# A change to a kernel

A Trainium2 kernel in raw Bass. Each change is traced through the code before it is run; then its result is given, and at the end why.

## The inputs

The reference program's inputs, by name, type and shape:

~~~text
L0_attn_x: float32 [4, 1024, 256]
L0_attn_c_attn_w: float32 [768, 256]
L0_attn_c_attn_b: float32 [768]
L0_attn_q2l_w: float32 [32, 16]
L0_attn_q2l_b: float32 [32]
L0_attn_kv2l_w: float32 [32, 16]
L0_attn_kv2l_b: float32 [32]
L0_attn_l2o_w: float32 [16, 32]
L0_attn_l2o_b: float32 [16]
L0_attn_wqk_w: float32 [32, 32]
L0_attn_wqk_b: float32 [32]
L0_attn_cproj_w: float32 [256, 256]
L0_attn_cproj_b: float32 [256]
L0_ffn_w_qkv: float32 [256, 768]
L0_ffn_w_o: float32 [256, 256]
L0_ffn_g1: float32 [256]
L0_ffn_b1: float32 [256]
L0_ffn_wg: float32 [256, 8]
L0_ffn_w1: float32 [8, 256, 1024]
L0_ffn_bb1: float32 [8, 1024]
L0_ffn_w2: float32 [8, 1024, 256]
L0_ffn_bb2: float32 [8, 256]
L0_ffn_g2: float32 [256]
L0_ffn_b2: float32 [256]
~~~

## The kernel

This version passes the check below. Parts that the changes do not touch are left out, as marked.

~~~python
from contextlib import ExitStack
import concourse.bass as bass
from concourse import mybir
import numpy as np
F32 = mybir.dt.float32
F32R = mybir.dt.float32r
BF16 = mybir.dt.bfloat16
FP16 = mybir.dt.float16
U32 = mybir.dt.uint32
ALU = mybir.AluOpType
ACT = mybir.ActivationFunctionType
AX = mybir.AxisListType
P = 128
B, T, C = 4, 1024, 256
H, HD, L = 16, 16, 32
NH = B * H
E, F = 8, 1024
CC = C // P
CH = 512
NT = CH // P
KB = T // P
TT = B * T // P
# ... lines 23 to 25 left out
PACKS = {
    "latent": dict(
# ... lines 28 to 35 left out
        wv=CC * C,
# ... lines 37 to 44 left out
    "block": dict(
# ... lines 46 to 51 left out
        before=P,
# ... lines 53 to 69 left out
def attention_constants(i):
# ... lines 71 to 88 left out
    return {
# ... lines 90 to 97 left out
        "wv": w[2 * C:].T.reshape(CC, P, C).transpose(1, 0, 2),
# ... lines 99 to 105 left out
def block_constants(i):
    chunks = lambda a: a.reshape(CC, P, -1).transpose(1, 0, 2)
    f = lambda n: i["L0_ffn_" + n]
    out = {
        "wqkv2": chunks(f("w_qkv")), "wo2": chunks(f("w_o")), "wg": chunks(f("wg")),
        "ident": np.eye(P, dtype=np.float32), "eps": np.full((P, 1), EPS, np.float32),
        "before": np.triu(np.ones((P, P), np.float32), 1), "ones": np.ones((P, P), np.float32),
# ... lines 113 to 118 left out
    return np.stack([np.cos(angle), np.sin(angle)], 1).astype(np.float32)
def over_chunks(eng, chunk):
    for half in range(2):
        chunk(0, half, half == 0)
# ... lines 123 to 128 stand in the diff
    def sbuf(self, name, shape, dt=F32):
        return self.ctx.enter_context(self.nc.sbuf_tensor(name, shape, dt))
    def psum(self, name, shape, dt=F32):
        return self.ctx.enter_context(self.nc.psum_tensor(name, shape, dt))
# ... lines 133 to 139 left out
def compose_weights(nc, t, packed, cst, rope_dram, rope, wlat, blat, wout, cout):
# ... lines 141 to 149 left out
    with nc.Block() as block:
# ... lines 151 to 156 left out
        def _(pe):
            pe.wait_ge(loaded, 48)
            step = 0
            for w in range(2):
                for g in range(2):
                    if step >= 2:
                        pe.wait_ge(moved, step - 1)
                    for cc in range(CC):
                        last = nc.tensor.matmul(ps[step % 2][:, cc * C:(cc + 1) * C], rows[w][:, g, cc * P:(cc + 1) * P],
                                                to_latent[w].rearrange("p e m -> p (e m)"), start=True, stop=True)
                    last.then_inc(made, 1)
                    step += 1
            pe.wait_ge(moved, step - 1)
# ... lines 170 to 174 left out
            step += 1
            for hg in range(4):
                pe.wait_ge(moved, step - 1)
                nc.tensor.matmul(ps[step % 2][:, 0:C], l2o[:, hg, :], cproj[:, hg // 2, :], start=True, stop=True).then_inc(made, 1)
                step += 1
            pe.wait_ge(moved, step)
            for g in range(2):
# ... lines 182 to 184 left out
                step += 1
            pe.wait_ge(moved, step - 1)
# ... lines 187 to 192 left out
        def _(dve):
            step = 0
            for w in range(2):
                for g in range(2):
                    dve.wait_ge(made, step + 1)
                    nc.vector.tensor_copy(wlat[:, :, w, :, g, :],
                                          ps[step % 2][:, :].rearrange("p (c e m) -> p c e m", c=CC, e=2)).then_inc(moved, 1)
                    step += 1
            dve.wait_ge(made, step + 1)
# ... lines 202 to 206 left out
            step += 1
            for hg in range(4):
                dve.wait_ge(made, step + 1)
                nc.vector.tensor_copy(t1[:, hg, :], ps[step % 2][:, 0:C]).then_inc(moved, 1)
                step += 1
            for g in range(2):
                dve.wait_ge(made, step + 1)
                nc.vector.tensor_copy(wout[:, g, :], ps[g][:, 0:C]).then_inc(moved, 1)
                step += 1
            dve.wait_ge(made, step + 1)
            nc.vector.tensor_tensor(cout[:, :], ps[0][:, 0:C], c("cproj_bias"), ALU.add).then_inc(moved, 1)
def latent_projections(nc, t, x, cst, rope, wlat, blat, qk, vs):
    ps_t = [t.psum(f"lp_t{n}", [P, CH]) for n in range(2)]
    ps_pair = [[t.psum(f"lp_pair{n}{e}", [P, CH]) for e in range(2)] for n in range(2)]
# ... lines 221 to 227 stand in the diff
    rstd = t.sbuf("lp_rstd", [P, NT])
    prod = t.sbuf("lp_prod", [P, 4, CH])
    rot = t.sbuf("lp_rot", [P, 2, 2, CH])
    out = t.sbuf("lp_out", [P, 4, 2, 2, CH], F32R)
# ... lines 232 to 234 left out
    xn_ready, turned, xT_ready = (t.sem("lp_" + n) for n in ("xn_ready", "turned", "xT_ready"))
    pair_ready, products, rot_ready, q_ready = (t.sem("lp_" + n) for n in ("pair_ready", "products", "rot_ready", "q_ready"))
    hi_ready, lo_ready, v_ready, v_used, zeroed = (t.sem("lp_" + n) for n in ("hi_ready", "lo_ready", "v_ready", "v_used", "zeroed"))
    out_left = [t.sem(f"lp_out_left{r}") for r in range(4)]
# ... lines 239 to 241 left out
    wv = const(cst, "wv").rearrange("p (c n) -> p c n", c=CC)
    bv = const(cst, "bv").rearrange("p (h d) -> p h d", h=H)
    xt = x.rearrange("b (s j p) c -> (b s) p j c", s=2, p=P)
    chunks = 2 * B
    with nc.Block() as block:
        @block.sync
        def _(sp):
            for half in range(2):
                sp.dma_start(xc[:, half], xt[half]).then_inc(x_in[half], 16)
            def chunk(b, half, more):
                ck = 2 * b + half
                if more:
                    sp.wait_ge(xn_ready, NT * (ck + 1))
                    sp.dma_start(xc[:, half], xt[bass.ds(ck + 2, 1)].rearrange("a p j c -> p (a j) c")).then_inc(x_in[half], 16)
                for r in range(4):
                    w, g = r // 2, r % 2
                    sp.wait_ge(lo_ready, 2 * (4 * ck + r + 1))
                    for hl in range(2):
                        for e in range(2):
                            dst = qk[w][hl][bass.ds(b * H + g * 8, 8), e * HD:(e + 1) * HD, half * CH:(half + 1) * CH]
                            sp.dma_start(dst, out[:, r, hl, e, :].bitcast(F32)).then_inc(out_left[r], 16)
                sp.wait_ge(v_used, NT * (ck + 1))
                for j in range(NT):
                    kb = half * NT + j
                    dst = vs[bass.ds(b * H, H), :, kb * 2 * HD:(kb + 1) * 2 * HD].rearrange("h p e -> p h e")
                    sp.dma_start(dst, vt[:, j]).then_inc(v_left, 16)
            with sp.Fori(0, B - 1) as b:
                for half in range(2):
                    chunk(b, half, True)
            for half in range(2):
                chunk(B - 1, half, False)
            for r in range(4):
                sp.wait_ge(out_left[r], 16 * 4 * chunks)
            sp.wait_ge(v_left, 16 * NT * chunks)
        @block.vector
# ... lines 277 to 283 stand in the diff
                    nc.vector.bn_stats(stats[:, j], xc[:, half, j, :]).then_inc(stats_done, 1)
                dve.wait_ge(stats_done, NT * (ck + 1))
                nc.vector.memset(std[:, :], 0.0)
                for j in range(NT):
                    nc.vector.bn_aggr(mv[:, j], stats[:, j]).then_inc(var_ready, 1)
                dve.wait_ge(std_ready, ck + 1)
                nc.vector.reciprocal(rstd[:, :], std[:, :]).then_inc(rstd_ready, 1)
                dve.wait_ge(rstd_ready, ck + 1)
                if not first:
                    dve.wait_ge(turned, CC * ck)
# ... lines 294 to 301 stand in the diff
                        nc.vector.scalar_tensor_tensor(out=prod[:, k], in0=ps_pair[r % 2][e][:, :], scalar=blat[:, w, e, g:g + 1],
                                                       in1=table, op0=ALU.add, op1=ALU.mult).then_inc(products, 1)
                    dve.wait_ge(products, 4 * (n + 1))
                    nc.vector.tensor_tensor(rot[:, r % 2, 0], prod[:, 0], prod[:, 1], ALU.subtract).then_inc(rot_ready, 1)
                    nc.vector.tensor_tensor(rot[:, r % 2, 1], prod[:, 2], prod[:, 3], ALU.add).then_inc(rot_ready, 1)
                    dve.wait_ge(hi_ready, 2 * (n + 1))
# ... lines 308 to 316 left out
                    dve.wait_ge(zeroed, 2)
                else:
                    dve.wait_ge(v_left, 16 * NT * ck)
                for j in range(NT):
# ... lines 321 to 340 stand in the diff
                        act.wait_ge(rot_ready, 2 * (n + 1))
                    if not first:
                        act.wait_ge(out_left[r], 64 * ck)
                    for e in range(2):
                        if w == 0:
                            ins = nc.scalar.activation(out[:, r, 0, e, :], ps_q[e][:, :], ACT.Identity, bias=wqk_bias[:, e:e + 1])
# ... lines 347 to 364 stand in the diff
                    if not (first and r < 2):
# ... lines 366 to 372 stand in the diff
                    n = 4 * ck + r
                    pe.wait_ge(rot_ready, 2 * (n + 1))
                    if r == 1:
                        pe.wait_ge(lo_ready, 2 * n)
                    elif not first:
                        pe.wait_ge(lo_ready, 2 * (n - 2))
                    for o in range(2):
                        for e in range(2):
                            last = nc.tensor.matmul(ps_q[o][:, :], wqk[:, o, e, :], rot[:, r % 2, e], start=(e == 0), stop=(e == 1))
                    last.then_inc(q_ready, 1)
                pair(0)
                pair(1)
# ... lines 385 to 398 stand in the diff
    ps_p = [t.psum(f"mi_p{n}", [P, CH]) for n in range(4)]
    oc = t.sbuf("mi_o", [P, 2, NT, C])
    xc = t.sbuf("mi_x", [P, 2, NT, C])
    oT = t.sbuf("mi_oT", [P, CC, CH])
    nT = t.sbuf("mi_nT", [P, CC, CH])
# ... lines 404 to 411 left out
    out = t.sbuf("mi_out", [P, 4, 2, CH], F32R)
    vt = t.sbuf("mi_v", [P, NT, H, 2 * HD])
    names = ("turned", "oT_ready", "y_ready", "y_used", "nT_ready", "n_turned", "p_ready", "hi_ready", "lo_ready", "v_ready", "v_used",
             "yn_ready", "x1_ready", "n1_ready", "zeroed")
    turned, oT_ready, y_ready, y_used, nT_ready, n_turned, p_ready, hi_ready, lo_ready, v_ready, v_used, yn_ready, x1_ready, \
# ... lines 417 to 419 left out
    out_left = [t.sem(f"mi_out_left{r}") for r in range(4)]
# ... lines 421 to 427 left out
    chunks = 2 * B
    HG = H // 4
    with nc.Block() as block:
        @block.sync
        def _(sp):
# ... lines 433 to 439 left out
            def chunk(b, half, more):
                ck = 2 * b + half
                sp.wait_ge(x1_ready, ck + 1)
                if more:
                    load(b + 1, half)
                sp.dma_start(x1t[bass.ds(ck, 1)].rearrange("a p j c -> p (a j) c"), x1c[:, :, :]).then_inc(x1_left, 16)
                sp.wait_ge(n1_ready, NT * (ck + 1))
                sp.dma_start(n1t[bass.ds(ck, 1)].rearrange("a p j c -> p (a j) c"), n1c[:, :, :]).then_inc(n1_left, 16)
                for r in range(4):
                    w, g = r // 2, r % 2
                    sp.wait_ge(lo_ready, 4 * ck + r + 1)
                    for hl in range(2):
                        dst = qk[w][hl][bass.ds(b * H + g * 8, 8), 0:HD, half * CH:(half + 1) * CH]
                        sp.dma_start(dst, out[:, r, hl, :].bitcast(F32)).then_inc(out_left[r], 16)
                sp.wait_ge(v_used, 2 * (ck + 1))
                for j in range(NT):
                    kb = half * NT + j
                    dst = vs[bass.ds(b * H, H), :, kb * 2 * HD:(kb + 1) * 2 * HD].rearrange("h p e -> p h e")
                    sp.dma_start(dst, vt[:, j]).then_inc(v_left, 16)
            with sp.Fori(0, B - 1) as b:
                for half in range(2):
                    chunk(b, half, True)
            for half in range(2):
                chunk(B - 1, half, False)
            for r in range(4):
                sp.wait_ge(out_left[r], 16 * 2 * chunks)
# ... lines 466 to 469 left out
        def _(dve):
            nc.vector.memset(vt[:, :, :, HD + 1:], 0.0).then_inc(zeroed, 1)
            nc.vector.memset(vt[:, :, :, HD:HD + 1], 1.0).then_inc(zeroed, 1)
            def norm(ck, k, src, dst, ready):
# ... lines 474 to 478 left out
                    nc.vector.bn_aggr(mv[:, k, j], stats[:, k, j]).then_inc(var_ready[k], 1)
                dve.wait_ge(std_ready[k], ck + 1)
                nc.vector.reciprocal(rstd[:, k, :], std[:, k, :]).then_inc(rstd_ready[k], 1)
# ... lines 482 to 488 stand in the diff
                    nc.vector.tensor_tensor(y[:, 2 * k:2 * k + 2], ps_y[k][:, :].rearrange("p (j n) -> p j n", j=2),
                                            cout[:, :].unsqueeze(1).to_broadcast([P, 2, C]), ALU.add).then_inc(y_used, 1)
                dve.wait_ge(y_used, 2 * (ck + 1))
                norm(ck, 0, y, yn, yn_ready)
                dve.wait_ge(yn_ready, NT * (ck + 1))
                dve.wait_ge(x_in[half], 16 * (b + 1))
                if not first:
                    dve.wait_ge(x1_left, 16 * ck)
                nc.vector.tensor_tensor(x1c[:, :, :], xc[:, half], yn[:, :, :], ALU.add).then_inc(x1_ready, 1)
                dve.wait_ge(x1_ready, ck + 1)
# ... lines 499 to 504 stand in the diff
                    nc.vector.tensor_tensor(out[:, r, 1, :], ps_p[r][:, :], out[:, r, 0, :].bitcast(F32), ALU.subtract).then_inc(lo_ready, 1)
                if first:
                    dve.wait_ge(zeroed, 2)
                else:
                    dve.wait_ge(v_left, 16 * NT * ck)
                for k in range(2):
# ... lines 511 to 539 stand in the diff
                for cc in range(CC):
# ... lines 541 to 578 stand in the diff
    ps_l = t.psum("af_l", [P, NT, E])
    oc = t.sbuf("af_o", [P, 2, NT, C])
    nc1 = t.sbuf("af_n", [P, 2, NT, C])
    oT = t.sbuf("af_oT", [P, CC, CH])
    hT = t.sbuf("af_hT", [P, CC, CH])
# ... lines 584 to 591 left out
    names = ("turned", "oT_ready", "y_ready", "y_used", "stats_done", "var_ready", "std_ready", "rstd_ready", "yn_ready", "yg_ready",
             "h_ready", "h_turned", "hT_ready", "l_ready", "l_used")
    turned, oT_ready, y_ready, y_used, stats_done, var_ready, std_ready, rstd_ready, yn_ready, yg_ready, h_ready, h_turned, hT_ready, \
# ... lines 595 to 603 left out
    with nc.Block() as block:
        @block.sync
        def _(sp):
# ... lines 607 to 613 left out
            def chunk(b, half, more):
                ck = 2 * b + half
                sp.wait_ge(h_ready, ck + 1)
                if more:
                    load(b + 1, half)
                sp.dma_start(ht[bass.ds(ck, 1)].rearrange("a p j c -> p (a j) c"), hc[:, half]).then_inc(h_left[half], 16)
            with sp.Fori(0, B - 1) as b:
                for half in range(2):
                    chunk(b, half, True)
            for half in range(2):
                chunk(B - 1, half, False)
# ... lines 625 to 631 stand in the diff
                    dve.wait_ge(y_ready, 2 * ck + k + 1)
                    nc.vector.tensor_tensor(y[:, 2 * k:2 * k + 2], ps_y[k][:, :].rearrange("p (j n) -> p j n", j=2),
                                            nc1[:, half, 2 * k:2 * k + 2], ALU.add).then_inc(y_used, 1)
                dve.wait_ge(y_used, 2 * (ck + 1))
                for j in range(NT):
                    nc.vector.bn_stats(stats[:, j], y[:, j, :]).then_inc(stats_done, 1)
                dve.wait_ge(stats_done, NT * (ck + 1))
                nc.vector.memset(std[:, :], 0.0)
                for j in range(NT):
                    nc.vector.bn_aggr(mv[:, j], stats[:, j]).then_inc(var_ready, 1)
                dve.wait_ge(std_ready, ck + 1)
                nc.vector.reciprocal(rstd[:, :], std[:, :]).then_inc(rstd_ready, 1)
                dve.wait_ge(rstd_ready, ck + 1)
                for j in range(NT):
                    nc.vector.tensor_scalar(yn[:, j], y[:, j], mv[:, j, 0:1], rstd[:, j:j + 1], ALU.subtract, ALU.mult).then_inc(yn_ready, 1)
# ... lines 647 to 678 stand in the diff
                    last.then_inc(turned, 1)
                pe.wait_ge(oT_ready, CC * (ck + 1))
                if not first:
                    pe.wait_ge(y_used, 2 * ck)
                for j in range(NT):
                    for cc in range(CC):
                        last = nc.tensor.matmul(ps_y[j // 2][:, (j % 2) * C:(j % 2 + 1) * C], oT[:, cc, j * P:(j + 1) * P], wo[:, cc, :],
# ... lines 686 to 691 stand in the diff
                        last = nc.tensor.transpose(ps_t[cc][:, j * P:(j + 1) * P], hc[:, half, j, cc * P:(cc + 1) * P], ident)
                    last.then_inc(h_turned, 1)
                pe.wait_ge(hT_ready, CC * (ck + 1))
                if not first:
                    pe.wait_ge(l_used, ck)
                for j in range(NT):
# ... lines 698 to 704 stand in the diff
    index = t.sbuf("ro_index", [P, TT, 8], U32)
    chosen = t.sbuf("ro_chosen", [P, TT, 2])
    onehot = t.sbuf("ro_onehot", [P, TT, 2, E])
    count = t.sbuf("ro_count", [P, TT, E])
# ... lines 709 to 723 left out
    step, gap_ready, egap_ready, counted, ranked, zeroed, filled = (
        t.sem("ro_" + n) for n in ("step", "gap_ready", "egap_ready", "counted", "ranked", "zeroed", "filled"))
    with nc.Block() as block:
# ... lines 727 to 740 left out
        def _(pe):
            pe.wait_ge(counted, 1)
            flat = count[:, :, :].rearrange("p t e -> p (t e)")
            nc.tensor.matmul(ps[:, 0].rearrange("p t e -> p (t e)"), const(cst, "before"), flat, start=True, stop=True)
            nc.tensor.matmul(ps[:, 1].rearrange("p t e -> p (t e)"), const(cst, "ones"), flat, start=True, stop=True).then_inc(ranked, 1)
        @block.vector
        def _(dve):
            done = 0
            def link(ins):
                nonlocal done
                done += 1
                ins.then_inc(step, 1)
                dve.wait_ge(step, done)
# ... lines 754 to 800 left out
def scatter_rows(nc, t, h, place, xs):
# ... lines 802 to 805 left out
    with nc.Block() as block:
        @block.sync
        def _(sp):
            for n in range(RINGS):
                sp.dma_start(rows[n][:, :], ht[n]).then_inc(h_in[n], 16)
            with sp.Fori(1, TT // RINGS) as k:
# ... lines 812 to 823 left out
def split_expert_weights(nc, t, w1, w2, w1s, w2s, bb_dram, bb):
# ... lines 825 to 830 left out
    with nc.Block() as block:
        @block.sync
        def _(sp):
            for dst, src_bb in zip(bb, bb_dram):
                sp.dma_start(dst[:, :, :], src_bb).then_inc(bb_in, 16)
# ... lines 836 to 842 left out
        def _(act):
            for e in range(E):
                for w, pair in enumerate((w1s, w2s)):
                    act.wait_ge(w_in[w][e % 2], 16 * (e // 2 + 1))
                    nc.scalar.copy(pair[0][:, e].rearrange("p a b -> p (a b)"), stage[w][e % 2][:, :]).then_inc(hi, 1)
        @block.vector
        def _(dve):
            for e in range(E):
                for w, pair in enumerate((w1s, w2s)):
                    dve.wait_ge(hi, 2 * e + w + 1)
                    nc.vector.tensor_tensor(pair[1][:, e].rearrange("p a b -> p (a b)"), stage[w][e % 2][:, :],
                                            pair[0][:, e].rearrange("p a b -> p (a b)"), ALU.subtract).then_inc(lo, 1)
def experts(nc, t, cst, xs, ys, tile_expert, bb, w1s, w2s):
# ... lines 856 to 870 left out
    turned, xh_ready, xl_ready, h_ready, gelu_ready, ah_ready, al_ready, y_ready, y_used = (
        t.sem("ex_" + n) for n in ("turned", "xh_ready", "xl_ready", "h_ready", "gelu_ready", "ah_ready", "al_ready", "y_ready", "y_used"))
# ... lines 873 to 876 left out
    def over_pairs(eng, step):
        for par in range(2):
            step(0, par, par == 0)
        with eng.Fori(1, PAIRS) as k:
            for par in range(2):
                step(k, par, False)
    def expert_of(eng, tile):
        return eng.value_load(tile_expert[0:1, bass.ds(tile, 1)] if not isinstance(tile, int) else tile_expert[0:1, tile:tile + 1],
                              min_val=0, max_val=E - 1)
    with nc.Block() as block:
        @block.sync
        def _(sp):
            for par in range(2):
                sp.dma_start(xc[:, par], xst[par]).then_inc(x_in[par], 16)
            def load(k, par):
                sp.wait_ge(turned, 2 * k + par + 1)
                sp.dma_start(xc[:, par], row(xst[bass.ds(2 * (k + 1) + par, 1)])).then_inc(x_in[par], 16)
            def store(k, par):
                sp.wait_ge(y_used, 2 * k + par + 1)
# ... lines 896 to 898 left out
            with sp.Fori(1, PAIRS - 1) as k:
# ... lines 900 to 908 left out
        def _(pe):
            def turn(k, par, first):
# ... lines 911 to 916 left out
                last.then_inc(turned, 1)
# ... lines 918 to 932 left out
            def second_product(k, par, first):
                i = 2 * k + par
                e = expert_of(pe, i)
                if not first:
                    pe.wait_ge(y_used, i - 1)
# ... lines 938 to 955 left out
            with pe.Fori(1, PAIRS - 1) as k:
# ... lines 957 to 966 left out
        def _(act):
            def step(k, par, first):
                i = 2 * k + par
                act.wait_ge(turned, i + 1)
                if not (isinstance(k, int) and k == 0):
                    act.wait_ge(h_ready, 2 * (i - 1))
                nc.scalar.copy(xh[:, par], ps_x[:, :, :]).then_inc(xh_ready, 1)
# ... lines 974 to 984 left out
            step(0, 0, True)
            step(0, 1, True)
            gelu(0, 0, True)
            step(1, 0, False)
            gelu(0, 1, True)
            step(1, 1, False)
            with act.Fori(1, PAIRS - 1) as k:
                gelu(k, 0, False)
                step(k + 1, 0, False)
                gelu(k, 1, False)
                step(k + 1, 1, False)
# ... lines 996 to 998 left out
        def _(dve):
# ... lines 1000 to 1013 left out
            def add_bias(k, par, first):
# ... lines 1015 to 1019 left out
                nc.vector.tensor_tensor(yc[:, par], ps_y[par][:, :], bb2[:, bass.ds(e, 1), :].rearrange("p a n -> p (a n)"),
                                        ALU.add).then_inc(y_used, 1)
# ... lines 1022 to 1030 left out
            with dve.Fori(1, PAIRS - 1) as k:
# ... lines 1032 to 1040 left out
def combine(nc, t, cst, weight, place, ys, h, x1, out):
# ... lines 1042 to 1056 left out
    part_ready, sum_ready, n_ready, gained_ready, v_ready, vn_ready, ready = (
        t.sem("co_" + n) for n in ("part_ready", "sum_ready", "n_ready", "gained_ready", "v_ready", "vn_ready", "ready"))
# ... lines 1059 to 1063 left out
    chunks = 2 * B
    with nc.Block() as block:
# ... lines 1066 to 1075 left out
        def _(sp):
# ... lines 1077 to 1079 left out
            def chunk(b, half, more):
                ck = 2 * b + half
                sp.wait_ge(ready, ck + 1)
                sp.dma_start(one(tiles(out)[bass.ds(ck, 1)]), result[:, half]).then_inc(left[half], 16)
                if more:
                    load(b + 1, half)
            for half in range(2):
                load(0, half)
            with sp.Fori(0, B - 1) as b:
                for half in range(2):
                    chunk(b, half, True)
            for half in range(2):
                chunk(B - 1, half, False)
            for half in range(2):
                sp.wait_ge(left[half], 16 * B)
        @block.scalar
        def _(act):
            def chunk(b, half, first):
                for k in range(2):
                    act.wait_ge(var_ready[k], NT * (2 * b + half + 1))
                    nc.scalar.activation(std[:, k, :], mv[:, k, :, 1], ACT.Sqrt, bias=eps).then_inc(std_ready[k], 1)
            over_chunks(act, chunk)
        @block.vector
        def _(dve):
            def norm(ck, k, src, dst, ready):
# ... lines 1105 to 1113 left out
                for j in range(NT):
                    nc.vector.tensor_scalar(dst[:, j], src[:, j], mv[:, k, j, 0:1], rstd[:, k, j:j + 1], ALU.subtract, ALU.mult).then_inc(ready, 1)
            def chunk(b, half, first):
                ck = 2 * b + half
                dve.wait_ge(h_in[half], 16 * (b + 1))
                dve.wait_ge(y_in[half], 16 * 2 * NT * (b + 1))
                share = lambda j, e: weight[:, bass.ds(ck * NT + j, 1), e]
                for j in range(NT):
                    nc.vector.scalar_tensor_tensor(out=part[:, j], in0=y[:, half, j, 0], scalar=share(j, 0), in1=hc[:, half, j],
                                                   op0=ALU.mult, op1=ALU.add).then_inc(part_ready, 1)
                dve.wait_ge(part_ready, NT * (ck + 1))
                for j in range(NT):
                    nc.vector.scalar_tensor_tensor(out=s[:, j], in0=y[:, half, j, 1], scalar=share(j, 1), in1=part[:, j],
                                                   op0=ALU.mult, op1=ALU.add).then_inc(sum_ready, 1)
                dve.wait_ge(sum_ready, NT * (ck + 1))
                norm(ck, 0, s, norm1, n_ready)
                dve.wait_ge(n_ready, NT * (ck + 1))
                nc.vector.tensor_tensor(gained[:, :, :], norm1[:, :, :], over_tiles(const(cst, "g2")), ALU.mult).then_inc(gained_ready, 1)
                dve.wait_ge(gained_ready, ck + 1)
                nc.vector.tensor_tensor(v[:, :, :], gained[:, :, :], over_tiles(const(cst, "b2")), ALU.add).then_inc(v_ready, 1)
                dve.wait_ge(v_ready, ck + 1)
                norm(ck, 1, v, vn, vn_ready)
                dve.wait_ge(vn_ready, NT * (ck + 1))
                dve.wait_ge(x_in[half], 16 * (b + 1))
                if not isinstance(b, int):
                    dve.wait_ge(left[half], 16 * b)
                nc.vector.tensor_tensor(result[:, half], xc[:, half], vn[:, :, :], ALU.add).then_inc(ready, 1)
            over_chunks(dve, chunk)
# ... lines 1142 to 1147 left out
def attention(nc, t, name, cst, masks, qk, vs, part_rows, scale, os):
# ... lines 1149 to 1158 left out
    oT = t.sbuf(f"{name}_oT", [P, 2, 512])
# ... lines 1160 to 1166 left out
    zeroed, s_ready, s_reduced, st_ready, p_ready, pv_done = (
        t.sem(f"{name}_" + n) for n in ("zeroed", "s_ready", "s_reduced", "st_ready", "p_ready", "pv_done"))
    joined, high, split_ready, mT_ready, mrow_ready = (
        t.sem(f"{name}_" + n) for n in ("joined", "high", "split_ready", "mT_ready", "mrow_ready"))
    oT_ready, o_turned, recip_ready, o_ready = (t.sem(f"{name}_" + n) for n in ("oT_ready", "o_turned", "recip_ready", "o_ready"))
    LOADS = 16 * 7
    groups = NH // 4
    def over_groups(eng, body):
        body(0, True, False)
        with eng.Fori(1, groups - 1) as g:
            body(g, False, False)
        body(groups - 1, False, True)
    with nc.Block() as block:
# ... lines 1180 to 1227 left out
        def _(dve):
# ... lines 1229 to 1232 left out
            def join(m, parity):
# ... lines 1234 to 1237 left out
                nc.vector.tensor_copy(split[:, parity, 0], maxima[:, parity, 0:KB]).then_inc(high, 1)
                dve.wait_ge(high, m + 1)
# ... lines 1240 to 1275 left out
            with dve.Fori(2, groups - 1) as g:
# ... lines 1277 to 1280 left out
        def _(act):
            def take_output(g, qc, first):
# ... lines 1283 to 1285 left out
                nc.scalar.copy(oT[:, qc, :], ps_o[qc][:, :]).then_inc(oT_ready, 1)
            def body(g, first, last):
                for h in range(4):
                    n = 4 * g + h
                    for u in range(UNITS):
# ... lines 1291 to 1295 left out
                        nc.scalar.activation(prob[:, u % 3, 0:width], ps_st[u % 2][:, 0:width], ACT.Exp, scale=scale).then_inc(p_ready, 1)
# ... lines 1297 to 1304 left out
            with act.Fori(2, groups) as g:
# ... lines 1306 to 1308 left out
        def _(pe):
# ... lines 1310 to 1319 left out
            def column_scores(n, u, slot, first):
                qc, j, q0 = COLUMNS[u]
                width = 512 * (qc + 1) - q0
                if not first:
                    pe.wait_ge(p_ready, UNITS * n + u - 1)
# ... lines 1325 to 1329 left out
            def value_product(n, u, h):
                qc, j, q0 = COLUMNS[u]
                width = 512 * (qc + 1) - q0
                pe.wait_ge(p_ready, UNITS * n + u + 1)
# ... lines 1334 to 1338 left out
            def turn_output(g, qc):
                pe.wait_ge(oT_ready, 2 * g + qc + 1)
                for q in range(4):
                    last = nc.tensor.transpose(ps_m[:, q * P:(q + 1) * P], oT[:, qc, q * P:(q + 1) * P], ident)
# ... lines 1343 to 1348 left out
            def body(g, first, last):
                for h in range(4):
                    n = 4 * g + h
                    for u in range(UNITS):
# ... lines 1353 to 1359 left out
                        if u >= LAG:
                            if h == 0 and not first and u == LAG:
                                pe.wait_ge(oT_ready, 2 * g - 1)
                            if h == 0 and not first and u == LAG + 4:
                                pe.wait_ge(oT_ready, 2 * g)
# ... lines 1365 to 1388 left out
def build(nc, a, outs):
    internal = lambda name, shape, dt=F32: nc.dram_tensor(name, shape, dt, kind="Internal").ap()
    qk = [[internal(f"{w}_{hl}", [NH, 2 * HD, T]) for hl in ("high", "low")] for w in "qk"]
    vs = internal("v_rows", [NH, P, KB * 2 * HD])
    os = internal("attended", [NH // 4 * 2, P, 4, 4 * HD])
    x1, n1, h = (internal(n, [B, T, C]) for n in ("x1", "n1", "h_rows"))
    xs, ys = (internal(n, [TILES * P, C]) for n in ("sorted_rows", "expert_rows"))
    sems = []
    with ExitStack() as whole:
# ... lines 1398 to 1415 left out
        with ExitStack() as ctx:
# ... lines 1417 to 1419 left out
            wlat = t.sbuf("w_latent", [P, CC, 2, 2, 2, P])
            blat = t.sbuf("b_latent", [P, 2, 2, 2])
            with ExitStack() as inner:
                compose_weights(nc, Tools(nc, inner, sems), {which: a[which] for which in PACKS}, cst, a["rope"], rope, wlat, blat, wout, cout)
            with ExitStack() as inner:
                latent_projections(nc, Tools(nc, inner, sems), a["x"], cst, rope, wlat, blat, qk, vs)
# ... lines 1426 to 1454 left out
def kernel(**inputs):
# ... lines 1456 to 1470 left out
    out = nc.dram_tensor("out_dram", (B, T, C), F32, kind="ExternalOutput").ap()
# ... lines 1472 to 1474 left out
~~~

## The check

Each version is built for the chip and then run in the instruction-level simulator with its race detector on. The run must end, and the outputs must be finite and agree with the reference within bounds. A version can fail by a data race, a semaphore race, a deadlock, NaN or inf, wrong values, a read of memory that it has not written, or a refusal by the build. The simulator fills memory that was never written with NaN and refuses most reads of bytes that still belong to an earlier tile.

## Change 1, to the kernel above

~~~diff
--- before.py
+++ after.py
@@ -123,6 +123,20 @@
     with eng.Fori(1, B) as b:
         for half in range(2):
             chunk(b, half, False)
+def over_chunks_ahead(eng, begin, finish):
+    def ahead(b, half):
+        begin(b, half, False)
+        return True
+    begin(0, 0, True)
+    finish(0, 0, True, lambda: ahead(0, 1))
+    finish(0, 1, False, lambda: ahead(1, 0))
+    with eng.Fori(1, B - 1) as b:
+        finish(b, 0, False, lambda: ahead(b, 1))
+        finish(b, 1, False, lambda: ahead(b + 1, 0))
+    finish(B - 1, 0, False, lambda: ahead(B - 1, 1))
+    finish(B - 1, 1, False, lambda: False)
+def beyond_first_batch(b):
+    return not isinstance(b, int) or b > 0
 class Tools:
     def __init__(self, nc, ctx, sems):
         self.nc, self.ctx, self.sems = nc, ctx, sems
@@ -221,7 +235,7 @@
     ps_q = [t.psum(f"lp_q{e}", [P, CH]) for e in range(2)]
     xc = t.sbuf("lp_x", [P, 2, NT, C])
     xn = t.sbuf("lp_xn", [P, NT, C])
-    xT = t.sbuf("lp_xT", [P, CC, CH])
+    xT = t.sbuf("lp_xT", [P, 2, CC, CH])
     stats = t.sbuf("lp_stats", [P, NT, 6])
     mv = t.sbuf("lp_mv", [P, NT, 2])
     std = t.sbuf("lp_std", [P, NT])
@@ -277,7 +291,7 @@
         def _(dve):
             nc.vector.memset(vt[:, :, :, HD + 1:], 0.0).then_inc(zeroed, 1)
             nc.vector.memset(vt[:, :, :, HD:HD + 1], 1.0).then_inc(zeroed, 1)
-            def chunk(b, half, first):
+            def begin(b, half, first):
                 ck = 2 * b + half
                 dve.wait_ge(x_in[half], 16 * b + 16)
                 for j in range(NT):
@@ -294,8 +308,12 @@
                 for j in range(NT):
                     nc.vector.tensor_scalar(xn[:, j], xc[:, half, j, :], mv[:, j, 0:1], rstd[:, j:j + 1],
                                             ALU.subtract, ALU.mult).then_inc(xn_ready, 1)
+            def finish(b, half, first, ahead):
+                ck = 2 * b + half
                 for r in range(4):
                     w, g, n = r // 2, r % 2, 4 * ck + r
+                    if r == 2:
+                        ahead()
                     dve.wait_ge(pair_ready, n + 1)
                     cos, sin = (rope[:, k, half * CH:(half + 1) * CH] for k in range(2))
                     for k, (e, table) in enumerate(((0, cos), (1, sin), (1, cos), (0, sin))):
@@ -321,20 +339,24 @@
                     dve.wait_ge(v_ready, 2 * ck + j // 2 + 1)
                     nc.vector.tensor_tensor(vt[:, j, :, 0:HD], ps_t[j // 2][:, (j % 2) * C:(j % 2 + 1) * C].rearrange("p (h d) -> p h d", h=H),
                                             bv, ALU.add).then_inc(v_used, 1)
-            over_chunks(dve, chunk)
+            over_chunks_ahead(dve, begin, finish)
         @block.scalar
         def _(act):
-            def chunk(b, half, first):
+            def begin(b, half, first):
                 ck = 2 * b + half
                 act.wait_ge(var_ready, NT * (ck + 1))
                 nc.scalar.activation(std[:, :], mv[:, :, 1], ACT.Sqrt, bias=eps).then_inc(std_ready, 1)
-                if not first:
-                    act.wait_ge(v_ready, 2 * ck)
+                if beyond_first_batch(b):
+                    act.wait_ge(v_ready, 2 * (ck - 1))
                 for cc in range(CC):
                     act.wait_ge(turned, CC * ck + cc + 1)
-                    nc.scalar.copy(xT[:, cc, :], ps_t[cc][:, :]).then_inc(xT_ready, 1)
+                    nc.scalar.copy(xT[:, half, cc, :], ps_t[cc][:, :]).then_inc(xT_ready, 1)
+            def finish(b, half, first, ahead):
+                ck = 2 * b + half
                 for r in range(4):
                     w, n = r // 2, 4 * ck + r
+                    if r == 2:
+                        ahead()
                     if w == 0:
                         act.wait_ge(q_ready, 2 * ck + r + 1)
                     else:
@@ -347,18 +369,20 @@
                         else:
                             ins = nc.scalar.copy(out[:, r, 0, e, :], rot[:, r % 2, e])
                         ins.then_inc(hi_ready, 1)
-            over_chunks(act, chunk)
+            over_chunks_ahead(act, begin, finish)
         @block.tensor
         def _(pe):
-            def chunk(b, half, first):
+            def begin(b, half, first):
                 ck = 2 * b + half
                 pe.wait_ge(xn_ready, NT * (ck + 1))
-                if not first:
-                    pe.wait_ge(v_used, NT * ck)
+                if beyond_first_batch(b):
+                    pe.wait_ge(v_used, NT * (ck - 1))
                 for cc in range(CC):
                     for j in range(NT):
                         last = nc.tensor.transpose(ps_t[cc][:, j * P:(j + 1) * P], xn[:, j, cc * P:(cc + 1) * P], ident)
                     last.then_inc(turned, 1)
+            def finish(b, half, first, ahead):
+                ck = 2 * b + half
                 pe.wait_ge(xT_ready, CC * (ck + 1))
                 def pair(r):
                     w, g, n = r // 2, r % 2, 4 * ck + r
@@ -366,7 +390,7 @@
                         pe.wait_ge(products, 4 * (n - 1))
                     for e in range(2):
                         for cc in range(CC):
-                            last = nc.tensor.matmul(ps_pair[r % 2][e][:, :], wlat[:, cc, w, e, g, :], xT[:, cc, :],
+                            last = nc.tensor.matmul(ps_pair[r % 2][e][:, :], wlat[:, cc, w, e, g, :], xT[:, half, cc, :],
                                                     start=(cc == 0), stop=(cc == CC - 1))
                     last.then_inc(pair_ready, 1)
                 def apply_wqk(r):
@@ -385,14 +409,18 @@
                 apply_wqk(0)
                 pair(2)
                 apply_wqk(1)
-                pair(3)
+                if ahead():
+                    pair(3)
+                    pe.wait_ge(xT_ready, CC * (ck + 2))
+                else:
+                    pair(3)
                 for j in range(NT):
                     for cc in range(CC):
-                        last = nc.tensor.matmul(ps_t[j // 2][:, (j % 2) * C:(j % 2 + 1) * C], xT[:, cc, j * P:(j + 1) * P], wv[:, cc, :],
+                        last = nc.tensor.matmul(ps_t[j // 2][:, (j % 2) * C:(j % 2 + 1) * C], xT[:, half, cc, j * P:(j + 1) * P], wv[:, cc, :],
                                                 start=(cc == 0), stop=(cc == CC - 1))
                     if j % 2:
                         last.then_inc(v_ready, 1)
-            over_chunks(pe, chunk)
+            over_chunks_ahead(pe, begin, finish)
 def between_attentions(nc, t, x, os, cst, wout, cout, x1, n1, qk, vs):
     ps_t = [t.psum(f"mi_t{n}", [P, CH]) for n in range(2)]
     ps_y = [t.psum(f"mi_y{n}", [P, CH]) for n in range(2)]
@@ -482,7 +510,7 @@
                 dve.wait_ge(rstd_ready[k], ck + 1)
                 for j in range(NT):
                     nc.vector.tensor_scalar(dst[:, j], src[:, j], mv[:, k, j, 0:1], rstd[:, k, j:j + 1], ALU.subtract, ALU.mult).then_inc(ready, 1)
-            def chunk(b, half, first):
+            def begin(b, half, first):
                 ck = 2 * b + half
                 for k in range(2):
                     dve.wait_ge(y_ready, 2 * ck + k + 1)
@@ -499,6 +527,9 @@
                 if not first:
                     dve.wait_ge(n1_left, 16 * ck)
                 norm(ck, 1, x1c, n1c, n1_ready)
+            def finish(b, half, first, ahead):
+                ck = 2 * b + half
+                ahead()
                 for r in range(4):
                     n = 4 * ck + r
                     dve.wait_ge(hi_ready, n + 1)
@@ -511,29 +542,39 @@
                     dve.wait_ge(v_ready, 2 * ck + k + 1)
                     nc.vector.tensor_copy(vt[:, 2 * k:2 * k + 2, :, 0:HD],
                                           ps_y[k][:, :].rearrange("p (j h d) -> p j h d", j=2, h=H)).then_inc(v_used, 1)
-            over_chunks(dve, chunk)
+            over_chunks_ahead(dve, begin, finish)
         @block.scalar
         def _(act):
             def deviation(ck, k):
                 act.wait_ge(var_ready[k], NT * (ck + 1))
                 nc.scalar.activation(std[:, k, :], mv[:, k, :, 1], ACT.Sqrt, bias=eps).then_inc(std_ready[k], 1)
-            def chunk(b, half, first):
-                ck = 2 * b + half
+            def take_transposed(ck, src_turned, dst, done):
                 for cc in range(CC):
-                    act.wait_ge(turned, CC * ck + cc + 1)
-                    nc.scalar.copy(oT[:, cc, :], ps_t[cc][:, :]).then_inc(oT_ready, 1)
+                    act.wait_ge(src_turned, CC * ck + cc + 1)
+                    nc.scalar.copy(dst[:, cc, :], ps_t[cc][:, :]).then_inc(done, 1)
+            def high(ck, r, first):
+                act.wait_ge(p_ready, 4 * ck + r + 1)
+                if not first:
+                    act.wait_ge(out_left[r], 32 * ck)
+                nc.scalar.copy(out[:, r, 0, :], ps_p[r][:, :]).then_inc(hi_ready, 1)
+            def begin(ck, before):
+                take_transposed(ck, turned, oT, oT_ready)
                 deviation(ck, 0)
+                for r in range(2):
+                    before(r)
                 deviation(ck, 1)
-                for cc in range(CC):
-                    act.wait_ge(n_turned, CC * ck + cc + 1)
-                    nc.scalar.copy(nT[:, cc, :], ps_t[cc][:, :]).then_inc(nT_ready, 1)
-                for r in range(4):
-                    n = 4 * ck + r
-                    act.wait_ge(p_ready, n + 1)
-                    if not first:
-                        act.wait_ge(out_left[r], 32 * ck)
-                    nc.scalar.copy(out[:, r, 0, :], ps_p[r][:, :]).then_inc(hi_ready, 1)
-            over_chunks(act, chunk)
+                for r in range(2, 4):
+                    before(r)
+                take_transposed(ck, n_turned, nT, nT_ready)
+            begin(0, lambda r: None)
+            begin(1, lambda r: high(0, r, True))
+            begin(2, lambda r: high(1, r, False))
+            with act.Fori(1, B - 1) as b:
+                for half in range(2):
+                    begin(2 * b + half + 1, lambda r: high(2 * b + half, r, False))
+            begin(2 * B - 1, lambda r: high(2 * B - 2, r, False))
+            for r in range(4):
+                high(2 * B - 1, r, False)
         @block.tensor
         def _(pe):
             def turn(src, done):
@@ -541,38 +582,46 @@
                     for j in range(NT):
                         last = nc.tensor.transpose(ps_t[cc][:, j * P:(j + 1) * P], src[:, j, cc * P:(cc + 1) * P], ident)
                     last.then_inc(done, 1)
-            def chunk(b, half, first):
+            def begin(b, half, first):
                 ck = 2 * b + half
                 pe.wait_ge(o_in[half], 16 * HG * (b + 1))
                 if not first:
                     pe.wait_ge(nT_ready, CC * ck)
                 turn(oc[:, half], turned)
                 pe.wait_ge(oT_ready, CC * (ck + 1))
-                if not first:
-                    pe.wait_ge(v_used, 2 * ck)
+                if beyond_first_batch(b):
+                    pe.wait_ge(v_used, 2 * (ck - 1))
                 for j in range(NT):
                     for cc in range(CC):
                         last = nc.tensor.matmul(ps_y[j // 2][:, (j % 2) * C:(j % 2 + 1) * C], oT[:, cc, j * P:(j + 1) * P], wout[:, cc, :],
                                                 start=(cc == 0), stop=(cc == CC - 1))
                     if j % 2:
                         last.then_inc(y_ready, 1)
+            def turn_n1(ck):
                 pe.wait_ge(n1_ready, NT * (ck + 1))
                 turn(n1c, n_turned)
+            def finish(b, half, first, ahead):
+                ck = 2 * b + half
+                if first:
+                    turn_n1(0)
                 pe.wait_ge(nT_ready, CC * (ck + 1))
+                more = ahead()
                 for r in range(4):
                     if not first:
                         pe.wait_ge(lo_ready, 4 * (ck - 1) + r + 1)
                     for cc in range(CC):
                         last = nc.tensor.matmul(ps_p[r][:, :], wqkv[:, cc, r * P:(r + 1) * P], nT[:, cc, :], start=(cc == 0), stop=(cc == CC - 1))
                     last.then_inc(p_ready, 1)
-                pe.wait_ge(y_used, 2 * (ck + 1))
+                pe.wait_ge(y_used, 2 * (ck + (2 if more else 1)))
                 for j in range(NT):
                     for cc in range(CC):
                         last = nc.tensor.matmul(ps_y[j // 2][:, (j % 2) * C:(j % 2 + 1) * C], nT[:, cc, j * P:(j + 1) * P], wqkv[:, cc, 2 * C:],
                                                 start=(cc == 0), stop=(cc == CC - 1))
                     if j % 2:
                         last.then_inc(v_ready, 1)
-            over_chunks(pe, chunk)
+                if more:
+                    turn_n1(ck + 1)
+            over_chunks_ahead(pe, begin, finish)
 def after_attentions(nc, t, n1, os, cst, h, logits):
     ps_t = [t.psum(f"af_t{n}", [P, CH]) for n in range(2)]
     ps_y = [t.psum(f"af_y{n}", [P, CH]) for n in range(2)]
@@ -625,7 +674,7 @@
                 sp.wait_ge(h_left[half], 16 * B)
         @block.vector
         def _(dve):
-            def chunk(b, half, first):
+            def begin(b, half, first):
                 ck = 2 * b + half
                 dve.wait_ge(n_in[half], 16 * (b + 1))
                 for k in range(2):
@@ -647,32 +696,41 @@
                 dve.wait_ge(yn_ready, NT * (ck + 1))
                 nc.vector.tensor_tensor(yg[:, :, :], yn[:, :, :], over_tiles(const(cst, "g1")), ALU.mult).then_inc(yg_ready, 1)
                 dve.wait_ge(yg_ready, ck + 1)
-                if not isinstance(b, int):
+                if beyond_first_batch(b):
                     dve.wait_ge(h_left[half], 16 * b)
                 nc.vector.tensor_tensor(hc[:, half], yg[:, :, :], over_tiles(const(cst, "b1")), ALU.add).then_inc(h_ready, 1)
+            def finish(b, half, first, ahead):
+                ck = 2 * b + half
+                ahead()
                 dve.wait_ge(l_ready, ck + 1)
                 nc.vector.tensor_copy(logits[:, bass.ds(ck * NT, NT), :], ps_l[:, :, :]).then_inc(l_used, 1)
-            over_chunks(dve, chunk)
+            over_chunks_ahead(dve, begin, finish)
         @block.scalar
         def _(act):
-            def chunk(b, half, first):
-                ck = 2 * b + half
+            def take_transposed(ck, src_turned, dst, done):
                 for cc in range(CC):
-                    act.wait_ge(turned, CC * ck + cc + 1)
-                    nc.scalar.copy(oT[:, cc, :], ps_t[cc][:, :]).then_inc(oT_ready, 1)
+                    act.wait_ge(src_turned, CC * ck + cc + 1)
+                    nc.scalar.copy(dst[:, cc, :], ps_t[cc][:, :]).then_inc(done, 1)
+            def deviation(ck):
                 act.wait_ge(var_ready, NT * (ck + 1))
                 nc.scalar.activation(std[:, :], mv[:, :, 1], ACT.Sqrt, bias=eps).then_inc(std_ready, 1)
-                for cc in range(CC):
-                    act.wait_ge(h_turned, CC * ck + cc + 1)
-                    nc.scalar.copy(hT[:, cc, :], ps_t[cc][:, :]).then_inc(hT_ready, 1)
-            over_chunks(act, chunk)
+            def step(ck):
+                take_transposed(ck + 1, turned, oT, oT_ready)
+                take_transposed(ck, h_turned, hT, hT_ready)
+                deviation(ck + 1)
+            take_transposed(0, turned, oT, oT_ready)
+            deviation(0)
+            step(0)
+            with act.Fori(1, 2 * B - 1) as ck:
+                step(ck)
+            take_transposed(2 * B - 1, h_turned, hT, hT_ready)
         @block.tensor
         def _(pe):
-            def chunk(b, half, first):
+            def begin(b, half, first):
                 ck = 2 * b + half
                 pe.wait_ge(o_in[half], 16 * HG * (b + 1))
-                if not first:
-                    pe.wait_ge(hT_ready, CC * ck)
+                if beyond_first_batch(b):
+                    pe.wait_ge(hT_ready, CC * (ck - 1))
                 for cc in range(CC):
                     for j in range(NT):
                         last = nc.tensor.transpose(ps_t[cc][:, j * P:(j + 1) * P], oc[:, half, j, cc * P:(cc + 1) * P], ident)
@@ -686,6 +744,9 @@
                                                 start=(cc == 0), stop=(cc == CC - 1))
                     if j % 2:
                         last.then_inc(y_ready, 1)
+            def finish(b, half, first, ahead):
+                ck = 2 * b + half
+                ahead()
                 pe.wait_ge(h_ready, ck + 1)
                 for cc in range(CC):
                     for j in range(NT):
@@ -698,7 +759,7 @@
                     for cc in range(CC):
                         last = nc.tensor.matmul(ps_l[:, j, :], hT[:, cc, j * P:(j + 1) * P], wg[:, cc, :], start=(cc == 0), stop=(cc == CC - 1))
                 last.then_inc(l_ready, 1)
-            over_chunks(pe, chunk)
+            over_chunks_ahead(pe, begin, finish)
 def route(nc, t, cst, logits, weight, place, tile_expert, xs):
     ps = t.psum("ro_ps", [P, 2, TT, E])
     top = t.sbuf("ro_top", [P, TT, 8])
~~~

### Trace

1. Hunks in order.
   - Tools: adds `over_chunks_ahead` and `beyond_first_batch`.
   - latent: `xT` gains a half index (+4096 B per partition). DVE, ACT and PE split into begin/finish. The `v_used`, `v_ready` and `xT_ready` thresholds change, and `ps_t` is shared by transposes and V.
   - between: the same split, for DVE and PE. `ps_t`, `ps_y`, `ps_p`, `oT`, `nT`, `n1c`, and the `v_used` and `y_used` thresholds are touched.
   - after: the same split, for DVE and PE. `ps_t`, `hc`, `hT`, `ps_l`, `h_left`, `hT_ready`.

2. Driver trips with B = 4. begin(0), finish(0)+begin(1), finish(1)+begin(2). The loop b = 1, 2 runs finish(2)+begin(3) up to finish(5)+begin(6). Then finish(6)+begin(7), and finish(7) with nothing ahead. Each chunk is begun and finished once. `b + 1` in the loop is no int, so `beyond_first_batch` is true there, and begin(1, 0) has the int 1, also true. The counts agree.

3. latent, `ps_t` in the steady state. PE begin(ck) overwrites V(ck-2), and `pe.wait_ge(v_used, NT * (ck - 1))` counts chunks 0..ck-2. For ck = 2 that is 4. V(ck) overwrites the transposes of ck+1 after `pe.wait_ge(xT_ready, CC * (ck + 2))`. For ck = 0 that is 4, chunks 0 and 1 copied.

4. latent, last trip: does V(7) overwrite V(6) unread? finish(7) has no begin, so no `v_used` wait. But `pair(2)` of chunk 7 has n = 30 and waits `products` at 4*29 = 116, which needs DVE's r = 0 of chunk 7. DVE issues that after the adds that read V(6), and its queue is strict FIFO; the Trainium skill's VectorE page also has a DRAIN between ops that are not freed early. `apply_wqk(1)` demands r = 1 as well, whose products follow DVE's `hi_ready` wait for r = 0. DVE work well behind the V(6) adds must therefore have completed.

5. latent, `xT` and `xn`. ACT writes `xT[:, half]` of ck after `v_ready` 2*(ck-1), the last reader of ck-2. DVE rewrites `xn` after `turned` CC*ck. `mv` and `stats` of ck+1 are written after DVE's `pair_ready` wait for chunk ck, which stems from `xn` of ck. These close.

6. latent, deadlock? DVE r = 1 needs hi from ACT, which needs `apply_wqk(1)`, issued before PE's `ahead()`. All three then enter begin(ck+1): ACT gives `std_ready`, DVE gives `xn`, PE turns, ACT copies, and PE passes `xT_ready`. SP loaded ck+1 in its chunk ck-1. No cycle.

7. between, n1c and x1c. DVE begin(ck+1) runs before finish(ck)'s lows. Can it overwrite `n1c` before PE turned it? It first waits `y_ready` for ck+1, which PE makes in its `ahead()` after `pe.wait_ge(nT_ready, CC * (ck + 1))`. The turn of chunk ck is done by then. `x1_left` and `n1_left` cover the stores.

8. between, `ps_t`, `nT`, `oT`. turn_n1(ck+1) follows begin's `oT_ready` wait. The next turn waits `nT_ready` CC*ck. ACT rewrites `nT` after `n_turned`, whose transposes follow V(ck) on PE, where MATMULs complete in program order. ACT's highs cover chunks 0..7 once each, in the order begin(1)/high(0) to begin(7)/high(6), high(7).

9. between, `ps_y`, first and middle trips. PE issue order: y(0); y(1), V(0); y(2), V(1); and so on. y(2) overwrites V(0): begin(2) waits `v_used` at 2*1 = 2. V(1) overwrites y(2): finish(1) waits `y_used` at 2*(1+2) = 6. For ck = 4: y(5) waits `v_used` 8, V(0..3) read, and V(4) waits `y_used` 12. The middle holds.

10. between, `ps_y`, last trip. In finish(6), y(7) waits `v_used` 12 (V(0..5) read), then V(6) waits `y_used` 16 and is written. In finish(7) `ahead()` returns False, so no begin and no `v_used` wait runs. V(7) is the next writer of `ps_y`, and the bank now holds V(6), not y(7). Is the read of V(6) waited for? It needs `v_used` 14. PE's waits there are:
   - `nT_ready` 16, fed by `n1_ready` 32 from DVE begin(7), which DVE runs at the start of finish(6), before its V(6) copies;
   - `lo_ready` 4*6+r+1, at most 28, the last low of chunk 6, which DVE also issues before the V(6) copies;
   - `pe.wait_ge(y_used, 2 * (ck + (2 if more else 1)))` = 16, already met before V(6) was written.

11. Does anything transitive close it? DVE finish(6) is begin(7), four lows, `v_left` 16*4*6 = 384, then for k = 0, 1 `v_ready` 2*6+k+1 and `tensor_copy` from `ps_y[k]`. The event `lo_ready` 28 releases PE's `ps_p[3]` matmuls and then V(7), while DVE may still stand at `v_left`, a wait on DMAs. ACT's high(7) waits on `p_ready` only and orders nothing for PE. The removed `pe.wait_ge(v_used, 2 * ck)` (14 at ck = 7) was the line that covered this, and no remaining wait implies it. So PE's V(7) write and DVE's V(6) read of `ps_y[0]` and `ps_y[1]` are unordered, in the same bank and partitions. The Trainium skill's PSUM page makes a TensorE write beside a VectorE read of one bank and quadrant a collision. In latent the products wait saved the same spot; here the pipelined order leaves no such wait.

12. after. PE begin(ck) waits `hT_ready` CC*(ck-1), h(ck-2) taken. h(ck) turns after begin(ck+1)'s `oT_ready` wait. In the last trip h(7) follows h(6), whose `hT_ready` 14 finish(6) waited on before its logits. `hc[:, half]` of ck is rewritten after DVE's `l_ready` wait in finish(ck-2) and `h_left` 16*b. ACT's order turned(ck+1), h_turned(ck), deviation(ck+1) needs `h_ready` ck+1, made by begin(ck) already, so no cycle.

13. Weighing. No deadlock is found, and the indices and dtypes are unchanged. The full SBUF total cannot be formed from the printed lines; the growth is 4 KiB. The one fault met is step 10's: at the last chunk of `between_attentions` nothing orders PE's V(7) matmuls after DVE's copies of V(6). The lack of order holds on every schedule, so the race detector should report it; wrong values or a stale `v_rows` would only be its later sign. The forecast is a data race on `ps_y`.

Verdict before the run: it fails with a data race (chance of passing: 5 in 100).

### Result

The version failed with a data race.

~~~text
PsumBankConflict: PSUM bank conflict (core 0): PE WRITE(mi_y0) and the earlier DVE READ(mi_y0) both use PSUM bank 2, partitions 0-31, and nothing orders them: the earlier instruction is DVE instruction #1796 and engine PE is only synchronized with DVE instructions through #1795.
Prior Instruction I-5167 : DVE TensorCopy wait:S[mi_v_ready]>=13 out=[dt.float32@mi_v_set:[[2048, 128], [32, 32], [1, 16]]] in=[dt.float32@mi_y0_set:[[512, 128], [1, 512]]]  update:S[mi_v_used]++1
Current Instruction I-5742 :  PE Matmult wait:S[mi_y_used]>=16 out=[dt.float32@mi_y0_set:[[512, 128], [1, 256]]] in=[dt.float32@constants_set+641:[[3553, 128], [1, 256]], dt.float32@mi_nT_set:[[1024, 128], [1, 128]]] start_tensor_calc=True stop_tensor_calc=False tile_size=(128, 128) tile_position=(0, 0) 
~~~

## Trying a fix

Steps 10 and 11 found this: the read waiting `mi_v_ready` 13 is DVE's V(6) copy of `ps_y[0]`; the Matmult waiting `mi_y_used` 16 is PE's V(7). The repair restores the removed wait, `v_used` at 2 * 7 = 14, where nothing is begun ahead.

~~~diff
--- before.py
+++ after.py
@@ -613,5 +613,8 @@
                         last = nc.tensor.matmul(ps_p[r][:, :], wqkv[:, cc, r * P:(r + 1) * P], nT[:, cc, :], start=(cc == 0), stop=(cc == CC - 1))
                     last.then_inc(p_ready, 1)
-                pe.wait_ge(y_used, 2 * (ck + (2 if more else 1)))
+                if more:
+                    pe.wait_ge(y_used, 2 * (ck + 2))
+                else:
+                    pe.wait_ge(v_used, 2 * ck)
                 for j in range(NT):
                     for cc in range(CC):
~~~

At ck = 7, count 14 covers both V(6) copies, so `ps_y[0]` and `ps_y[1]` are free; the dropped wait for 16 was already met in `finish(6)`. Those copies need `v_ready` 14 and the stores of chunk 5, none of which depends on V(7), so no cycle arises. Other trips stay as they were, and no space is added. The remaining risk is a fault in `after_attentions`, whose ordering traced clean. Chance of passing: 90 in 100.

The patched version passed the check.

The run confirms the restored order and, with it, that `after_attentions` passes; no chip ran it. It cures the fault: PE now waits for both copies before V(7). Other trips keep their order, and nothing that was correct is given up: the dropped count of 16 was already met in `finish(6)`. The printed code shows no other place to mend, as the products wait holds V(7) back in `latent_projections`.

## Why change 1 failed

The deciding rule is the check's bank-conflict rule: a TensorE write and an earlier VectorE read of one bank and partitions need an order between them. The Trainium skill's PSUM page likewise calls such a pair a collision. Before the change, every chunk but the first had its `v_used` wait. The change moved that wait into `begin`, which the last finish does not call. A run on the chip could thus go wrong if the two overlap, and V of chunk 6 could be overwritten before its copy (not run).

The trace in hindsight. The forecast was right. Step 10 decided it by running the last trip with numbers, and step 11 ruled out an indirect link by naming `lo_ready` 28 as the last DVE event that PE waits for before V(7). Two side remarks are false. Step 11 says that ACT's high(7) waits on `p_ready` only, but `high(2 * B - 1, r, False)` also waits `out_left[r]` at 32*7 = 224; PE waits on nothing that high(7) makes before V(7), so the conclusion stands. Step 13 calls the indices unchanged, though `xT` gained the half index that step 1 lists. The space total left open in step 13 is settled, since the program was built and run. Step 4's closure of the same spot in latent holds: the patched version passed with no wait added there. Step 12 on `after_attentions`, which the failing run did not reach, agrees with the patched version's pass.

To carry over. When a software pipeline moves a wait into the stage that runs ahead, trace the last trip, where that stage is absent: check which earlier contents each shared buffer or PSUM bank then holds, and that a remaining wait, direct or through later work of the same reader, covers their reader.
